# A change to a kernel

A Trainium2 kernel in raw Bass. Each change is traced through the code before it is run; then its result is given, and at the end why.

## The inputs

From the reference program:

~~~python
kernel_name = 'mk_metaformer_d4_conv_nchw512_r4_a529e8'
~~~

The reference program's inputs, by name, type and shape:

~~~text
x: float32 [4, 128, 16, 16]
L0_conv_w_top: float32 [16, 128, 1, 1]
L0_conv_b_top: float32 [16]
L0_conv_w_center: float32 [16, 128, 1, 1]
L0_conv_b_center: float32 [16]
L0_conv_w_bottom: float32 [128, 128, 3, 3]
L0_conv_b_bottom: float32 [128]
L0_conv_w_out: float32 [128, 128, 3, 3]
L0_conv_b_out: float32 [128]
L0_ffn_gate_w: float32 [1, 128, 8]
L0_ffn_experts: float32 [8, 128, 128]
L1_conv_K_w: float32 [49, 128]
L1_conv_K_b: float32 [49]
L1_conv_conv0_w: float32 [128, 128]
L1_conv_conv0_b: float32 [128]
L1_conv_ln_w: float32 [128, 7, 7]
L1_conv_ln_b: float32 [128, 7, 7]
L1_conv_conv1_w: float32 [128, 128]
L1_conv_conv1_b: float32 [128]
L1_ffn_Wg: float32 [128, 8]
L1_ffn_W1: float32 [8, 128, 512]
L1_ffn_W2: float32 [8, 512, 128]
L2_conv_w_offset: float32 [3, 1, 3]
L2_conv_w_deform: float32 [1, 1, 3]
L2_conv_b_deform: float32 [1]
L2_ffn_Wg: float32 [128, 8]
L2_ffn_W1: float32 [8, 128, 512]
L2_ffn_b1: float32 [8, 512]
L2_ffn_W2: float32 [8, 512, 128]
L2_ffn_b2: float32 [8, 128]
L3_conv_conv_w: float32 [128, 1, 1, 1]
L3_conv_scale: float32 [1]
L3_conv_wf: float32 [1]
L3_ffn_w1: float32 [8, 128, 256]
L3_ffn_b1: float32 [8, 256]
L3_ffn_w2: float32 [8, 256, 128]
L3_ffn_b2: float32 [8, 128]
L3_ffn_wg: float32 [128, 8]
L3_ffn_bg: float32 [8]
~~~

## The kernel

This version passes the check below. Parts that the changes do not touch are left out, as marked.

~~~python
from contextlib import ExitStack
import numpy as np
import concourse.bass as bass
from concourse import mybir
F32 = mybir.dt.float32
F32R = mybir.dt.float32r
BF16 = mybir.dt.bfloat16
ALU = mybir.AluOpType
ACT = mybir.ActivationFunctionType
AX = mybir.AxisListType
C = 128
B = 4
SIDE = 16
PIX = SIDE * SIDE
N = B * PIX
HALF = N // 2
# ... lines 17 to 19 left out
E = 8
# ... lines 21 to 29 left out
QF = -(-(1 + 3 * FREQ) // C)
PARAM = {}
for _name, _cols in [
    ("b_bottom", 1), ("b_out", 1), ("b_top", 1), ("b_center", 1), ("w_top", PAB), ("w_center", PAB),
    ("gate_w", E), ("K_w", KK), ("K_b", 1), ("conv0_w", C), ("conv0_b", 1), ("ln_w", KK), ("ln_b", KK),
    ("conv1_w", C), ("conv1_b", C), ("Wg1", E), ("w_offset", 9), ("w_deform", 3), ("b_deform", 1),
    ("Wg2", E), ("L2_b1", E * 4), ("L2_b2", E), ("conv_w", C), ("scale", 1), ("wf", 1),
    ("wg3", E), ("bg3", E), ("L3_b1", E * 2), ("L3_b2", E),
]:
    PARAM[_name] = (sum(c for _, c in PARAM.values()), _cols)
PARAM_COLS = sum(c for _, c in PARAM.values())
CONST = {}
for _name, _cols in [("center", C), ("mean", C), ("eps6", 1), ("eps5", 1), ("ident", C), ("ones", C),
                     ("minus_i", 1), ("shift", 3 * C), ("base", 3 * C)]:
    CONST[_name] = (sum(c for _, c in CONST.values()), _cols)
NORM_CONSTS = CONST["ident"][0]
CONST_COLS = sum(c for _, c in CONST.values())
BLOCKS = 6
UNITS = BLOCKS * E
WIDE = 4 * E
MOE = [
    dict(layer=1, ln=3, q=4, act="Silu", router="Wg1", b1=None, b2=None),
    dict(layer=2, ln=5, q=4, act="Gelu", router="Wg2", b1="L2_b1", b2="L2_b2"),
    dict(layer=3, ln=7, q=2, act="Relu", router="wg3", b1="L3_b1", b2="L3_b2"),
]
START_CLOCK = 7
LAST_COLUMNS = (slice(0, HALF // 2), slice(HALF // 2, HALF))
SLOTS = 4
EARLY = 4
LN_EPS = ["eps6", "eps5"] * 4
SIGNALS = [
# ... lines 61 to 67 stand in the diff
    "bottom_done", "bottom_biased", "bottom_turned", "bottom_ready", "mixed", "mix_added", "mix_hi", "mix_lo",
    "out_conv_done", "x1_ready",
    "gates_done", "expert_out", "expert_kept", "sink_in", "sink_sum", "plan_turned", "plan_ready",
    "gate_ready", "gated", "gated_sum", "pool_gated", "pool_sum",
    "picked", "picked_turned", "combined", "combined_turned", "x2_ready",
    "keys_done", "key_max", "key_exp", "key_diag", "key_turned", "key_ready", "img_turned", "img_ready_act", "img_ready_dve",
    "filt_done", "filt_in", "filt0_done", "stat_in", "stat_sum", "filt_rstd_ln", "filt_rstd", "filt_act", "filt1_done", "filt1_ready",
    "img_freq", "img_freq_kept", "filt_freq", "freq_mult", "img_back", "x3_ready",
    "pooled_in", "offset_done", "pos_ready", "dist_done", "hat_ready", "deform_done", "deform_exp", "x5_ready",
    "alpha_in", "one_added", "sal_done", "sal_rectified", "sal_ready", "sal_sig", "x7_ready",
    "logits_done", "exp_in", "exp_out", "routed", "route_turned", "rows_ready",
    "w_split", "hidden_sums", "hidden", "hidden_hi_act", "hidden_lo", "part_sums", "scaled",
    "state_added", "last_sums", "last_scaled", "last_added",
]
def metaformer(nc, dram, out):
    ctx = ExitStack()
    with ctx:
        def sb(name, shape, dt=F32, scope=ctx):
            return scope.enter_context(nc.sbuf_tensor(name, shape, dt))
        s = {name: ctx.enter_context(nc.semaphore(name)) for name in SIGNALS}
        x = sb("x", [C, N])
        xn = sb("xn", [C, N])
        xh = sb("xh", [C, N], F32R)
        xl = sb("xl", [C, N], F32R)
        sq = sb("sq", [C, N])
        rstd = sb("rstd", [C, N])
        par = sb("par", [C, PARAM_COLS])
        cst = sb("cst", [C, CONST_COLS])
        quiet = sb("quiet", [C, 512], BF16)
        wa = sb("wa", [C, E, 1024])
        dft_x = sb("dft_x", [C, 2, QF * C])
# ... lines 99 to 120 left out
        picked = bot[0:E, :]
        with ExitStack() as scope:
            img_t = sb("img_t", [C, TT, C], scope=scope)
            key_d = sb("key_d", [KK, B, KK], scope=scope)
            keye = sb("keye", [KK, N], scope=scope)
            key_t = sb("key_t", [C, TT, KK], scope=scope)
            filt = sb("filt", [C, 4, B, KK], scope=scope)
            filt_t = sb("filt_t", [KK, B * C], scope=scope)
            img_f = sb("img_f", [C, QF, B * C], scope=scope)
            prod_f = sb("prod_f", [C, QF, B * C], scope=scope)
        with ExitStack() as scope:
            hidh = sb("hidh", [C, 2, 4, 512], F32R, scope)
            hidl = sb("hidl", [C, 2, 4, 512], F32R, scope)
            rows = sb("rows", [E, N], scope=scope)
            scores_all = sb("scores_all", [C, SLOTS, HALF], scope=scope)
            parts = sb("parts", [C, 2, HALF], scope=scope)
            pos = sb("pos", [C, 6, C], scope=scope)
            hat = sb("hat", [C, 6, C], scope=scope)
            spread = sb("spread", [C, 2, C], scope=scope)
            wh_all = sb("wh_all", [C, E, 1024], F32R, scope)
            wl_all = sb("wl_all", [C, E, 1024], F32R, scope)
        fm = sq[:, 0:HALF]
        at = [0]
        def piece(cols, rows=C):
            at[0] += cols
            assert at[0] <= 1024
            return small[0:rows, at[0] - cols:at[0]]
        mx, mx4, mxd, nmx, es, rs = piece(4), piece(1, B), piece(4, B), piece(4), piece(4), piece(4)
        plan, r8, r8b, top8 = piece(64), piece(8), piece(8), piece(8, E)
        pick_w, cnt = piece(64), piece(8)
        kmx, kbias, kes, krs = [piece(4, KK) for _ in range(4)]
# ... lines 152 to 158 stand in the diff
            return par[0:rows, at0:at0 + cols]
        def k(name, rows=C):
            at0, cols = CONST[name]
            return cst[0:rows, at0:at0 + cols]
        ident = k("ident")
        def half(t, h):
            return t[:, h * HALF:(h + 1) * HALF]
        def bank(n, rows=C, cols=512, first=0):
            return ps[0:rows, n, first:first + cols]
        def f32(t):
            return t.bitcast(F32)
        def tiles(t):
            return t.rearrange("p (t e) -> p t e", e=E)
        def over(t, n):
            return t.unsqueeze(2).to_broadcast([t.shape[0], t.shape[1], n])
        def again(t, n):
            return t.unsqueeze(1).to_broadcast([t.shape[0], n, t.shape[1]])
        def inside(t, b):
# ... lines 177 to 182 stand in the diff
            return 2 + h if n < 3 else 5 if (n, h) == (3, 1) else 7
        def work(t, n, h):
            return half(t, h) if n < 4 else t[:, 0:HALF]
        def x_ready(eng, version, h):
            if version == 0:
                eng.wait_ge(s[f"x{h}_loaded"], 16)
            elif version in (4, 6, 8):
                eng.wait_ge(s["state_added"], E * (version - 3 + h))
            else:
                eng.wait_ge(s[f"x{version}_ready"], h + 1)
        def wait_count(eng, name, value):
            if not isinstance(value, int) or value > 0:
                eng.wait_ge(s[name], value)
        def chunks(n):
            return 4 * min(n, WIDE) + 2 * max(n - WIDE, 0)
        def widths(n):
            return 4 if n < WIDE else 2
        def sums_bank(n, f):
            return f if n < WIDE else n % 2 * 2 + f
        def sums_free(n, f):
            if n <= WIDE:
                return chunks(n - 1) + f + 1 if n else 0
            return chunks(n - 2) + (2 if n == WIDE + 1 else 0) + f + 1
        def ends_half(n):
            return n % E == E - 1 and n < 4 * E
        def part_bank(n):
            return 4 + n % 2 if n < 5 * E else (4, 5, 7, 6)[n % 4]
        block = ctx.enter_context(nc.Block())
        @block.sync
        def _(sp):
            def spread_scores(k):
                m, h = divmod(k, 2)
                sp.wait_ge(s["rows_ready"], k + 1)
                sp.dma_start(dram["rows"][m][:, h * HALF:(h + 1) * HALF], half(rows, h)).then_inc(s["rows_stored"], 16)
                sp.wait_ge(s["rows_stored"], 16 * (k + 1))
                for n in range(k * E, (k + 1) * E):
# ... lines 219 to 224 left out
                    sp.dma_start(scores_all[:, slot, :], dram["rows"][m, e:e + 1, h * HALF:(h + 1) * HALF]
                                 .to_broadcast([C, HALF])).then_inc(s[f"scores{slot}_in"], 16)
            sp.dma_start(cst[:, 0:NORM_CONSTS], dram["consts"][:, 0:NORM_CONSTS]).then_inc(s["norm_consts_loaded"], 16)
            for h in range(2):
                sp.dma_start(half(x, h).rearrange("p (b n) -> p b n", b=2),
                             dram["x"][2 * h:2 * h + 2].rearrange("b c n -> c b n")).then_inc(s[f"x{h}_loaded"], 16)
            sp.dma_start(par[:], dram["params"]).then_inc(s["params_loaded"], 16)
            sp.dma_start(w33[:, 0], dram["w_bottom"]).then_inc(s["wb_loaded"], 16)
            sp.dma_start(cst[:, NORM_CONSTS:], dram["consts"][:, NORM_CONSTS:]).then_inc(s["consts_loaded"], 16)
            sp.dma_start(w33[:, 1], dram["w_out"]).then_inc(s["wo_loaded"], 16)
            sp.dma_start(we[:], dram["w_experts"]).then_inc(s["we_loaded"], 16)
            sp.dma_start(wa[:], dram["moe1"]).then_inc(s["moe1_loaded"], 16)
            sp.dma_start(dft_x[:], dram["dft_x"]).then_inc(s["dft_loaded"], 16)
            sp.dma_start(dft_k[:], dram["dft_k"]).then_inc(s["dft_loaded"], 16)
            sp.dma_start(dft_o[:], dram["dft_o"]).then_inc(s["dft_loaded"], 16)
            spread_scores(0)
            spread_scores(1)
            spread_scores(2)
            sp.wait_ge(s["w_split"], 2 * E)
            sp.dma_start(wa[:, :, 0:512], dram["moe3"]).then_inc(s["moe3_loaded"], 16)
            spread_scores(3)
            spread_scores(4)
            spread_scores(5)
            x_ready(sp, 8, 0)
            sp.dma_start(out[0:2].rearrange("b c n -> c b n"),
                         half(x, 0).rearrange("p (b n) -> p b n", b=2)).then_inc(s["stored"], 16)
            sp.wait_ge(s["last_added"], 1)
            sp.dma_start(out[2:3].rearrange("b c n -> c b n"), x[:, 2 * PIX:3 * PIX].unsqueeze(1)).then_inc(s["stored"], 16)
            x_ready(sp, 8, 1)
            sp.dma_start(out[3:4].rearrange("b c n -> c b n"), x[:, 3 * PIX:4 * PIX].unsqueeze(1)).then_inc(s["stored"], 16)
            sp.wait_ge(s["stored"], 48)
# ... lines 256 to 261 stand in the diff
                pool.tensor_copy(hi, src).then_inc(s["pool_step"], 1)
                pool.wait_ge(s["pool_step"], n)
                pool.tensor_tensor(lo, src, f32(hi), ALU.subtract).then_inc(done, 1)
            pool.wait_ge(s["wb_loaded"], 16)
            split(w33h[:, 0], w33l[:, 0], w33[:, 0], s["wb_split"], 1)
            pool.wait_ge(s["wo_loaded"], 16)
            split(w33h[:, 1], w33l[:, 1], w33[:, 1], s["wo_split"], 2)
            pool.wait_ge(s["we_loaded"], 16)
            split(weh[:], wel[:], we[:], s["we_split"], 3)
            gated = wb[:, POOL_T:TT]
            pool.wait_ge(s["expert_kept"], 2 * TT)
            pool.wait_ge(s["gate_ready"], 1)
            for t in range(POOL_T, TT):
                tile = wb[:, t, :].rearrange("p (e c) -> p e c", c=C)
                pool.tensor_tensor(tile, tile, over(gate[:, t * E:(t + 1) * E], C), ALU.mult).then_inc(s["pool_gated"], 1)
            pool.wait_ge(s["pool_gated"], TT - POOL_T)
            for i, w in enumerate((4 * C, 2 * C)):
                pool.tensor_tensor(gated[:, :, 0:w], gated[:, :, 0:w], gated[:, :, w:2 * w], ALU.add).then_inc(s["pool_sum"], 1)
                pool.wait_ge(s["pool_sum"], i + 1)
            pool.tensor_tensor(sq.rearrange("p (t c) -> p t c", c=C)[:, POOL_T:TT, :], gated[:, :, 0:C],
                               gated[:, :, C:2 * C], ALU.add).then_inc(s["pool_sum"], 1)
            def split_expert(e, w):
                pool.tensor_copy(wh_all[:, e, 0:w], wa[:, e, 0:w])
                pool.drain()
                for first in range(0, w, 512):
                    cols = slice(first, first + 512)
                    last = pool.tensor_tensor(wl_all[:, e, cols], wa[:, e, cols], f32(wh_all[:, e, cols]), ALU.subtract)
                last.then_inc(s["w_split"], 1)
            def add_part(n):
                h = n // E % 2
                if ends_half(n):
                    pool.wait_ge(s["state_added"], n + 1)
                    return
# ... lines 295 to 300 stand in the diff
                split_expert(e, 1024)
            pool.wait_ge(s["norm_lo"], 6)
            for n in range(E):
                for e in range(EARLY + 2 * n, min(EARLY + 2 * n + 2, E)):
                    split_expert(e, 1024)
                add_part(n)
# ... lines 307 to 318 stand in the diff
                add_part(n)
        @block.tensor
        def _(pe):
            def mm3(o, wh, wl, xhi, xlo, start=True, stop=True):
                pe.matmul(o, wh, xhi, start=start, stop=False)
                pe.matmul(o, wl, xhi, start=False, stop=False)
                return pe.matmul(o, wh, xlo, start=False, stop=stop)
            def center(n, h):
                x_ready(pe, n, h)
                pe.matmul(bank(center_bank(n, h)), k("center"), half(x, h), start=True, stop=True).then_inc(s["centered"], 1)
            def variance(n, h):
                pe.wait_ge(s["squared"], seq(n, h))
                pe.matmul(bank(variance_bank(n, h)), k("mean"), work(sq, n, h), start=True, stop=True).then_inc(s["variance"], 1)
            def norm(n, halves=(0, 1)):
                for h in halves:
                    center(n, h)
                for h in halves:
                    variance(n, h)
            def keep_clock(n, b):
                for _ in range(n):
                    pe.matmul(bank(b), quiet[:, 0:C], quiet[:], start=True, stop=True)
            pe.wait_ge(s["quiet_zero"], 1)
            keep_clock(START_CLOCK, 7)
            pe.wait_ge(s["norm_consts_loaded"], 16)
            norm(0)
            pe.wait_ge(s["params_loaded"], 16)
            for h in range(2):
                pe.wait_ge(s["normed"], h + 1)
                window = xp[:, 2 * h:2 * h + 2, 1:1 + SIDE, 1:1 + SIDE]
                for w, b0 in (("w_top", 0), ("w_center", 2)):
                    pe.matmul(bank(b0 + h, PAB), p(w), window, start=True, stop=True).then_inc(s["proj_done"], 1)
# ... lines 350 to 399 left out
            conv33(0, xph, xpl, s["norm_hi"], s["norm_lo"], 0, s["bottom_done"],
                   between={**{(0, 4 + b): lambda b=b: scores(b) for b in range(B)}, (1, 0): turn_max, (1, 1): spread_max,
                            (1, 3): lambda: turn_bottom(0), (1, 5): lambda: sum_exp(0), (1, 6): lambda: mix(0)})
            def gates(h):
                pe.wait_ge(s["normed"], 3 + h)
# ... lines 405 to 410 left out
            conv33(1, xph, xpl, s["mix_hi"], s["mix_lo"], 0, s["out_conv_done"],
                   between={(0, 2): lambda: turn_bottom(1), (0, 3): lambda: sum_exp(1), (0, 4): lambda: mix(1),
                            (1, 2): lambda: center(1, 0), (1, 4): lambda: variance(1, 0)})
# ... lines 414 to 416 left out
            pe.wait_ge(s["norm_hi"], 4)
            pe.wait_ge(s["norm_lo"], 4)
# ... lines 419 to 458 left out
            for h in range(2):
                pe.wait_ge(s["normed"], 5 + h)
# ... lines 461 to 523 left out
            def logits(kb):
                m, h = divmod(kb, 2)
                pe.wait_ge(s["normed"], seq(MOE[m]["ln"], h))
                if kb == 1:
                    pe.wait_ge(s["exp_in"], 1)
                for t in range(4):
                    last = pe.matmul(bank(7, cols=E, first=t * E), half(xn, h)[:, t * C:(t + 1) * C], p(MOE[m]["router"]),
                                     start=True, stop=True)
                last.then_inc(s["logits_done"], 1)
            def turn_route(kb):
                h = kb % 2
                pe.wait_ge(s["routed"], kb + 1)
                if kb == 1:
                    pe.wait_ge(s["rows_ready"], 1)
                for t in range(4):
                    last = pe.transpose(bank(6 if kb < 2 else 7, E, C, t * C), wgt[:, (4 * h + t) * E:(4 * h + t + 1) * E], ident)
                last.then_inc(s["route_turned"], 1)
            def front(n, chunks_of=None):
# ... lines 542 to 544 left out
                for f in range(q_n) if chunks_of is None else chunks_of:
                    if f == 0:
                        if e == 0:
                            pe.wait_ge(s["norm_hi"], 4 + kb + 1)
                            pe.wait_ge(s["norm_lo"], 4 + kb + 1)
# ... lines 550 to 554 left out
            def part_free(n):
                if n == 0:
                    pe.wait_ge(s["normed"], seq(3, 1))
# ... lines 558 to 607 left out
            def offsets(h):
                pe.wait_ge(s["pooled_in"], h + 1)
                pe.wait_ge(s["normed"], seq(4, h))
# ... lines 611 to 629 left out
            logits(0)
            front(0)
            logits(1)
            for n in range(E):
                first_half(n)
                second_half(n)
                if n == 0:
                    turn_route(0)
                elif n == 3:
                    turn_route(1)
            for kb in (1, 2):
                nx = kb + 1
                hh = nx % 2
                for j in range(E):
                    first_half(kb * E + j)
                    if j == 0:
                        center(4, hh)
                    elif j == 4:
                        variance(5, hh)
                    elif j == 5:
                        logits(nx)
                    elif j == 7:
                        turn_route(nx)
                    second_half(kb * E + j)
                    if j == 0:
                        if kb >= 2:
                            pe.wait_ge(s["rows_ready"], kb + 1)
                        variance(4, hh)
                    elif j == 1:
                        offsets(hh)
                    elif j == 2:
                        deform(hh)
                    elif j == 3:
                        center(5, hh)
            for j in range(E):
                first_half(3 * E + j)
# ... lines 666 to 684 stand in the diff
                    pe.wait_ge(s["rows_ready"], 5)
                    variance(6, 1)
                elif j == 4:
                    variance(7, 1)
                elif j == 5:
                    logits(5)
                elif j == 7:
                    turn_route(5)
                second_half(4 * E + j)
                if j == 0:
                    center(6, 1)
                elif j == 2:
                    saliency(1)
                elif j == 3:
                    center(7, 1)
            for j in range(E - 1):
                first_half(5 * E + j)
                second_half(5 * E + j)
            last_back()
        @block.scalar
        def _(act):
            def square(n, h):
                act.wait_ge(s["centered"], seq(n, h))
                act.activation(work(sq, n, h), bank(center_bank(n, h)), ACT.Square).then_inc(s["squared"], 1)
# ... lines 709 to 716 stand in the diff
            def norm(n, split=None):
                if n == 0:
                    act.wait_ge(s["norm_consts_loaded"], 16)
                    act.preload_act_table_set("natural_log_exp_and_others")
                if n == 1:
                    for h in range(2):
                        square(n, h)
                        inverse_root(n, h)
                        high_part(n, h)
                else:
                    for h in range(2):
                        square(n, h)
                    for h in range(2):
                        inverse_root(n, h)
            norm(0)
            for h in range(2):
                act.wait_ge(s["normed"], h + 1)
                act.activation(xph[:, 2 * h:2 * h + 2].rearrange("p b y x -> p (b y x)"),
                               xp[:, 2 * h:2 * h + 2].rearrange("p b y x -> p (b y x)"), ACT.Copy).then_inc(s["norm_hi"], 1)
            for h in range(2):
                act.wait_ge(s["proj_done"], 2 * h + 1)
                act.activation(half(top, h), bank(h, PAB), ACT.Identity, bias=p("b_top", PAB)).then_inc(s["top_ready"], 1)
            def bottom_bias(h):
                act.wait_ge(s["bottom_done"], h + 1)
                act.activation(half(bot, h), bank(4 + h), ACT.Identity, bias=p("b_bottom")).then_inc(s["bottom_biased"], 1)
            bottom_bias(0)
            for b in range(B):
                act.wait_ge(s["neg_max"], 1)
                act.activation(expo[:, b].rearrange("p j n -> p (j n)"), bank(b), ACT.Exp, bias=nmx[:, b:b + 1],
                               accum_out=es[:, b:b + 1]).then_inc(s["exp_done"], 1)
            def mix_high(h):
# ... lines 748 to 766 left out
            for b in range(B):
                if b % 2 == 0:
                    act.wait_ge(s["key_max"], b // 2 + 1)
                act.activation(keye[:, b * PIX:(b + 1) * PIX], bank(4 + b // 2, KK, PIX, b % 2 * PIX), ACT.Exp,
                               bias=kbias[:, b:b + 1], accum_out=kes[:, b:b + 1]).then_inc(s["key_exp"], 1)
# ... lines 772 to 774 left out
            for q in range(QF):
                act.wait_ge(s["img_freq"], q + 1)
                act.activation(img_f[:, q, :], bank(q % 4), ACT.Copy).then_inc(s["img_freq_kept"], 1)
                if q == 2:
                    act.wait_ge(s["stat_sum"], 2)
                    act.activation(st, bank(7, cols=B, first=B), ACT.Ln, bias=k("eps5"), scale=1.0 / (C * KK)).then_inc(s["filt_rstd_ln"], 1)
                    act.wait_ge(s["filt_rstd_ln"], 1)
                    act.activation(st, st, ACT.Exp, scale=-0.5).then_inc(s["filt_rstd"], 1)
            def hidden(n, f):
# ... lines 784 to 786 left out
                bias = p(spec["b1"])[:, e * q_n + f:e * q_n + f + 1] if spec["b1"] else 0.0
# ... lines 788 to 791 left out
                act.activation(hidh[:, n % 2, f, :], sums, func, bias=bias).then_inc(s["hidden_hi_act"], 1)
                act.activation(sums, sums, func, bias=bias).then_inc(s["hidden"], 1)
            def route_exp(kb):
                h = kb % 2
                act.wait_ge(s["exp_in"], kb + 1)
                act.activation(ew[:, 32 * h:32 * h + 32], lg2[:, 32 * h:32 * h + 32], ACT.Exp).then_inc(s["exp_out"], 1)
            def route_tanh(kb):
                h = kb % 2
                act.wait_ge(s["exp_in"], kb + 1)
                act.activation(ew[:, 32 * h:32 * h + 32], lg2[:, 32 * h:32 * h + 32], ACT.Tanh, scale=0.5).then_inc(s["exp_out"], 1)
            def hats(h, b):
                act.wait_ge(s["pos_ready"], 2 * h + b + 1)
                seg = pos[:, 3 * b:3 * b + 3, :].rearrange("p a c -> p (a c)")
                act.activation(seg, seg, ACT.Abs, bias=k("minus_i")).then_inc(s["dist_done"], 1)
                act.wait_ge(s["dist_done"], 2 * h + b + 1)
                act.activation(hat[:, 3 * b:3 * b + 3, :].rearrange("p a c -> p (a c)"), seg, ACT.Relu,
                               bias=1.0, scale=-1.0).then_inc(s["hat_ready"], 1)
            def gate_tanh(h):
                act.wait_ge(s["deform_done"], h + 1)
                act.activation(gate4[:, 2 * h:2 * h + 2], bank(6, cols=2), ACT.Tanh, bias=half_b,
                               scale=0.5).then_inc(s["deform_exp"], 1)
            def rectify(h):
                act.wait_ge(s["sal_done"], h + 1)
                act.activation(fm, bank(7), ACT.Relu).then_inc(s["sal_rectified"], 1)
            def saliency_tanh(h):
                act.wait_ge(s["sal_ready"], h + 1)
                act.activation(fm, fm, ACT.Tanh, scale=half_scale).then_inc(s["sal_sig"], 1)
            norm(3)
            for h in range(2):
                high_part(3, h)
            act.preload_act_table_set("silu_and_others")
            for n in range(E + 1):
                for f in range(4):
                    hidden(n, f)
# ... lines 826 to 853 stand in the diff
            for j in range(1, E):
                for f in range(4):
# ... lines 856 to 874 stand in the diff
            for j in range(0, E + 1):
                for f in range(2):
                    hidden(4 * E + j, f)
                    if (j, f) == (1, 1):
                        square(6, 1)
                    elif (j, f) == (2, 0):
                        inverse_root(6, 1)
                    elif (j, f) == (2, 1):
                        act.preload_act_table_set("exp_and_others")
                    elif (j, f) == (3, 0):
                        rectify(1)
                    elif (j, f) == (3, 1):
                        saliency_tanh(1)
                    elif (j, f) == (4, 1):
                        square(7, 1)
                    elif (j, f) == (5, 0):
                        act.preload_act_table_set("natural_log_exp_and_others")
                        inverse_root(7, 1)
                    elif (j, f) == (5, 1):
                        high_part(7, 1)
                    elif (j, f) == (6, 1):
                        route_exp(5)
            for n in range(5 * E + 1, UNITS):
                for f in range(2):
                    hidden(n, f)
        @block.vector
        def _(dve):
            steps = [0]
            def step(ins):
                steps[0] += 1
                ins.then_inc(s["dve_step"], 1)
                dve.wait_ge(s["dve_step"], steps[0])
            def norm(n):
                for h in range(2):
                    norm_half(n, h)
            def norm_half(n, h):
                dve.wait_ge(s["rstd"], seq(n, h))
                centered = bank(center_bank(n, h))
                if n == 0:
                    dve.wait_ge(s["borders_zero"], 1)
                    dve.tensor_tensor(xp[:, 2 * h:2 * h + 2, 1:1 + SIDE, 1:1 + SIDE],
                                      centered.rearrange("p (b y x) -> p b y x", b=2, y=SIDE),
                                      half(rstd, h).rearrange("p (b y x) -> p b y x", b=2, y=SIDE),
                                      ALU.mult).then_inc(s["normed"], 1)
                else:
                    dve.tensor_tensor(half(xn, h), centered, work(rstd, n, h), ALU.mult).then_inc(s["normed"], 1)
            def norm_low(n, h, count):
                dve.wait_ge(s["norm_hi"], count)
                dve.wait_ge(s["normed"], seq(n, h))
                dve.tensor_tensor(half(xl, h), half(xn, h), f32(half(xh, h)), ALU.subtract).then_inc(s["norm_lo"], 1)
            norm(0)
            for h in range(2):
                dve.wait_ge(s["norm_hi"], h + 1)
                dve.wait_ge(s["normed"], h + 1)
                seg = [t[:, 2 * h:2 * h + 2].rearrange("p b y x -> p (b y x)") for t in (xpl, xp, xph)]
                dve.tensor_tensor(seg[0], seg[1], f32(seg[2]), ALU.subtract).then_inc(s["norm_lo"], 1)
            dve.wait_ge(s["params_loaded"], 16)
            for h in range(2):
                dve.wait_ge(s["proj_done"], 2 * h + 2)
                dve.tensor_scalar(half(cen, h), bank(2 + h, PAB), p("b_center", PAB), None, ALU.add).then_inc(s["center_ready"], 1)
            shifts = k("shift").rearrange("p (d i) -> p d i", d=3)
            woff = p("w_offset")
            def shift_weights(j):
                step(dve.tensor_scalar(shiftw[:, j, :], shifts[:, 0, :], woff[:, 3 * j:3 * j + 1], None, ALU.mult))
                for d in range(1, 3):
                    step(dve.scalar_tensor_tensor(shiftw[:, j, :], shifts[:, d, :], woff[:, 3 * j + d:3 * j + d + 1],
                                                  shiftw[:, j, :], ALU.mult, ALU.add))
            dve.wait_ge(s["consts_loaded"], 16)
            for b in range(B):
                dve.wait_ge(s["scores_done"], b + 1)
                dve.tensor_reduce(mx[:, b:b + 1], bank(b), AX.X, ALU.max).then_inc(s["score_max"], 1)
# ... lines 946 to 970 left out
            step(dve.tensor_scalar(half_wf, p("wf"), -0.5, None, ALU.mult))
            step(dve.tensor_scalar(rest_wf, p("wf"), -0.5, 1.0, ALU.mult, ALU.add))
            step(dve.tensor_scalar(half_scale, p("scale"), 0.5, None, ALU.mult))
            step(dve.memset(pair, -BIG))
            step(dve.tensor_scalar(half_b, p("b_deform"), 0.5, None, ALU.mult))
# ... lines 976 to 1159 left out
            def pool_sums(n, h):
                dve.wait_ge(s["normed"], seq(n, h))
# ... lines 1162 to 1186 left out
            def add_rest(h):
                dve.tensor_scalar(half(x, h), half(x, h), rest_wf, None, ALU.add).then_inc(s["one_added"], 1)
# ... lines 1189 to 1191 left out
            def saliency_half(h):
                dve.wait_ge(s["sal_sig"], h + 1)
                dve.wait_ge(s["one_added"], h + 1)
                dve.scalar_tensor_tensor(half(x, h), fm, half_wf, half(x, h), ALU.mult, ALU.add).then_inc(s["x7_ready"], 1)
# ... lines 1196 to 1215 left out
            route_start(0)
            route_pick(0)
            for f in range(4):
                low(0, f)
                if f == 1:
                    route_end(0)
            for f in range(4):
                low(1, f)
                if f == 0:
                    route_start(1)
            keep_rows(0)
            route_pick(1)
            for f in range(4):
                low(2, f)
                if f == 1:
                    route_end(1)
            scale(0)
            scale(1)
            for n in range(3, E + 1):
                for f in range(4):
                    if f == 3:
                        scale(n - 1)
                    low(n, f)
                if n == 5:
                    keep_rows(1)
            for kb in (1, 2):
                nx = kb + 1
                hh = nx % 2
                for j in range(1, E + 1):
                    n = kb * E + j
                    for f in range(4):
# ... lines 1247 to 1279 stand in the diff
            for j in range(1, E + 1):
                n = 3 * E + j
                for f in range(widths(n)):
# ... lines 1283 to 1313 stand in the diff
                for f in range(2):
                    if (j, f) == (2, 1):
                        norm_half(6, 1)
                        pool_sums(6, 1)
                        saliency_inputs(1)
                    if f == 1:
                        scale(n - 1)
                    if (j, f) == (3, 1):
                        threshold(1)
                        add_rest(1)
                    elif (j, f) == (6, 1):
                        norm_low(7, 1, 4 + 6)
                    low(n, f)
                    if (j, f) == (3, 1):
                        saliency_half(1)
                    elif (j, f) == (5, 1):
                        norm_half(7, 1)
                    elif (j, f) == (6, 1):
                        route_start(5)
                        route_pick(5)
                    elif (j, f) == (7, 0):
                        route_end(5)
                    elif (j, f) == (8, 0):
                        keep_rows(5)
            low(5 * E + 1, 0)
            low(5 * E + 1, 1)
            for n in range(5 * E + 2, UNITS):
                for f in range(2):
                    low(n, f)
                scale(n - 2)
            scale(UNITS - 2)
            finish(UNITS - 1)
def constants():
    cols = {
        "center": np.eye(C) - 1.0 / C, "mean": np.full((C, C), 1.0 / C), "ident": np.eye(C), "ones": np.ones((C, C)),
# ... lines 1349 to 1414 left out
def kernel(**inputs):
# ... lines 1416 to 1424 left out
    dram["rows"] = nc.dram_tensor("rows_scratch", (len(MOE), E, N), F32, kind="Internal").ap()
# ... lines 1426 to 1429 left out
~~~

## The check

Each version is built for the chip and then run in the instruction-level simulator with its race detector on. The run must end, and the outputs must be finite and agree with the reference within bounds. A version can fail by a data race, a semaphore race, a deadlock, NaN or inf, wrong values, a read of memory that it has not written, or a refusal by the build. The simulator fills memory that was never written with NaN and refuses most reads of bytes that still belong to an earlier tile.

## Change 1, to the kernel above

~~~diff
--- before.py
+++ after.py
@@ -61,7 +61,7 @@
     "x0_loaded", "x1_loaded", "params_loaded", "norm_consts_loaded", "consts_loaded", "wb_loaded", "wo_loaded", "we_loaded", "dft_loaded", "rows_stored", "scores0_in", "scores1_in", "scores2_in", "scores3_in",
     "moe1_loaded", "moe2_loaded", "moe3_loaded", "stored",
     "borders_zero", "quiet_zero", "wb_split", "wo_split", "we_split", "pool_step",
-    "centered", "squared", "variance", "log_var", "rstd", "normed", "norm_hi", "norm_lo",
+    "centered", "squared", "variance", "log_var", "exponent", "var_kept", "rstd", "normed", "norm_hi", "norm_lo",
     "dve_step",
     "proj_done", "top_ready", "center_ready", "scores_done", "score_max", "max_turned", "max_diag", "max_spread",
     "neg_max", "exp_done", "exp_summed", "exp_recip",
@@ -152,7 +152,7 @@
         st = piece(4)
         pool4, wpool, gate4 = piece(4), piece(12), piece(4)
         lg, lg2, ew, oh1, oh2, wgt, rem, tops, pair, m8 = [piece(64) for _ in range(9)] + [piece(8)]
-        half_wf, rest_wf, half_b, half_scale = [piece(1) for _ in range(4)]
+        half_wf, rest_wf, half_b, half_scale, minus_half = [piece(1) for _ in range(5)]
         gate, share = oh1, oh2
         def p(name, rows=C):
             at0, cols = PARAM[name]
@@ -177,6 +177,8 @@
             return t[:, b, 1:1 + SIDE, 1:1 + SIDE]
         def seq(n, h):
             return 2 * n + h + 1 if n < 4 else 4 * (n // 2) + 2 * h + n % 2 + 1
+        def pool_roots(n, h):
+            return 2 * (n // 2 - 2) + 2 * h + n % 2 + 1
         def center_bank(n, h):
             return h if n < 3 else 4 if (n, h) == (3, 1) else 6
         def variance_bank(n, h):
@@ -256,6 +258,7 @@
         @block.gpsimd
         def _(pool):
             pool.memset(quiet[:], 0.0).then_inc(s["quiet_zero"], 1)
+            pool.memset(minus_half[:], -0.5).then_inc(s["exponent"], 1)
             pool.memset(xp[:], 0.0).then_inc(s["borders_zero"], 1)
             pool.memset(yp[:], 0.0).then_inc(s["borders_zero"], 1)
             def split(hi, lo, src, done, n):
@@ -295,6 +298,11 @@
                 wait_count(pool, "state_added", n)
                 pool.wait_ge(s["scaled"], n + 1)
                 pool.tensor_tensor(half(x, h), half(x, h), parts[:, n % 2, :], ALU.add).then_inc(s["state_added"], 1)
+            def inverse_root(n, h):
+                pool.wait_ge(s["exponent"], 1)
+                pool.wait_ge(s["var_kept"], pool_roots(n, h))
+                r = work(rstd, n, h)
+                pool.tensor_tensor(r, r, minus_half[:, 0:1].to_broadcast([C, HALF]), ALU.pow).then_inc(s["rstd"], 1)
             pool.wait_ge(s["filt_act"], 1)
             pool.wait_ge(s["moe1_loaded"], 16)
             for e in range(EARLY):
@@ -307,12 +315,24 @@
             pool.wait_ge(s["moe2_loaded"], 16)
             for n in range(E, 2 * E):
                 add_part(n)
+                if n % E == 0:
+                    inverse_root(4, 0)
                 pool.wait_ge(s["part_sums"], n + 1)
                 split_expert(n % E, 1024)
+                if n % E == 3:
+                    inverse_root(5, 0)
             for n in range(2 * E, 3 * E):
                 add_part(n)
+                if n % E == 0:
+                    inverse_root(4, 1)
+                elif n % E == 3:
+                    inverse_root(5, 1)
             for n in range(3 * E, 4 * E):
                 add_part(n)
+                if n % E == 0:
+                    inverse_root(6, 0)
+                elif n % E == 3:
+                    inverse_root(7, 0)
                 pool.wait_ge(s["moe3_loaded"], 16)
                 split_expert(n % E, 512)
             for n in range(4 * E, UNITS - 1):
@@ -666,19 +686,19 @@
                 if j == 0:
                     center(6, 0)
                 elif j == 3:
-                    variance(7, 0)
-                elif j == 4:
-                    logits(4)
-                elif j == 6:
-                    turn_route(4)
+                    center(7, 0)
                 second_half(3 * E + j)
                 if j == 0:
                     pe.wait_ge(s["rows_ready"], 4)
                     variance(6, 0)
                 elif j == 1:
                     saliency(0)
-                elif j == 2:
-                    center(7, 0)
+                elif j == 3:
+                    variance(7, 0)
+                elif j == 4:
+                    logits(4)
+                elif j == 6:
+                    turn_route(4)
             for j in range(E):
                 first_half(4 * E + j)
                 if j == 1:
@@ -709,8 +729,12 @@
             def inverse_root(n, h):
                 act.wait_ge(s["variance"], seq(n, h))
                 act.activation(work(rstd, n, h), bank(variance_bank(n, h)), ACT.Ln, bias=k(LN_EPS[n])).then_inc(s["log_var"], 1)
-                act.wait_ge(s["log_var"], seq(n, h))
+                act.wait_ge(s["log_var"], seq(n, h) if n < 4 else seq(n, h) - pool_roots(7, 0))
                 act.activation(work(rstd, n, h), work(rstd, n, h), ACT.Exp, scale=-0.5).then_inc(s["rstd"], 1)
+            def keep_variance(n, h):
+                act.wait_ge(s["variance"], seq(n, h))
+                act.wait_ge(s["normed"], seq(n, h) - 1)
+                act.activation(work(rstd, n, h), bank(variance_bank(n, h)), ACT.Identity, bias=k(LN_EPS[n])).then_inc(s["var_kept"], 1)
             def high_part(n, h):
                 act.wait_ge(s["normed"], seq(n, h))
                 act.activation(half(xh, h), half(xn, h), ACT.Copy).then_inc(s["norm_hi"], 1)
@@ -826,28 +850,27 @@
                     if n < 2 and f == 1:
                         route_tanh(n)
             for kb in (1, 2):
-                own = "silu_and_others" if kb == 1 else "gelu_and_others"
                 hh = (kb + 1) % 2
                 for j in range(1, E + 1):
                     for f in range(4):
                         hidden(kb * E + j, f)
                         if (j, f) == (1, 1):
                             square(4, hh)
-                        elif (j, f) in ((1, 3), (5, 1)):
-                            act.preload_act_table_set("natural_log_exp_and_others")
-                            inverse_root(4 if j == 1 else 5, hh)
-                            act.preload_act_table_set(own)
-                        elif (j, f) == (2, 3):
+                        elif (j, f) == (2, 0):
+                            keep_variance(4, hh)
+                        elif (j, f) == (3, 1):
                             hats(hh, 0)
-                        elif (j, f) == (3, 0):
+                        elif (j, f) == (3, 2):
                             hats(hh, 1)
-                        elif (j, f) == (3, 1):
+                        elif (j, f) == (4, 0):
                             gate_tanh(hh)
-                        elif (j, f) == (4, 3):
+                        elif (j, f) == (5, 0):
                             square(5, hh)
                         elif (j, f) == (5, 2):
+                            keep_variance(5, hh)
+                        elif (j, f) == (6, 0):
                             high_part(5, hh)
-                        elif (j, f) == (6, 1):
+                        elif (j, f) == (7, 0):
                             route_tanh(kb + 1)
                         elif (j, f) == (7, 3) and kb == 1:
                             act.preload_act_table_set("gelu_and_others")
@@ -856,19 +879,19 @@
                     hidden(3 * E + j, f)
                     if (j, f) == (1, 1):
                         square(6, 0)
-                    elif (j, f) in ((1, 3), (4, 1)):
-                        act.preload_act_table_set("natural_log_exp_and_others")
-                        inverse_root(6 if j == 1 else 7, 0)
-                        act.preload_act_table_set("gelu_and_others")
-                    elif (j, f) == (2, 1):
+                    elif (j, f) == (2, 0):
+                        keep_variance(6, 0)
+                    elif (j, f) == (3, 0):
                         rectify(0)
-                    elif (j, f) == (2, 2):
+                    elif (j, f) == (3, 2):
                         saliency_tanh(0)
-                    elif (j, f) == (3, 3):
+                    elif (j, f) == (4, 2):
                         square(7, 0)
-                    elif (j, f) == (4, 2):
+                    elif (j, f) == (5, 0):
+                        keep_variance(7, 0)
+                    elif (j, f) == (5, 2):
                         high_part(7, 0)
-                    elif (j, f) == (5, 1):
+                    elif (j, f) == (6, 2):
                         route_tanh(4)
                     elif (j, f) == (7, 3):
                         act.preload_act_table_set("natural_log_exp_and_others")
@@ -1247,33 +1270,32 @@
                         if f == 3:
                             scale(n - 1)
                         low(n, f)
-                        if (j, f) == (1, 3):
+                        if (j, f) == (2, 1):
                             norm_half(4, hh)
                             pool_sums(4, hh)
                             offset_inputs(hh)
-                        elif (j, f) == (2, 0):
+                        elif (j, f) == (2, 2):
                             deform_inputs(hh)
-                        elif (j, f) == (2, 1):
+                        elif (j, f) == (2, 3):
                             positions(hh, 0)
-                        elif (j, f) == (2, 2):
+                        elif (j, f) == (3, 0):
                             positions(hh, 1)
-                        elif (j, f) == (3, 1):
+                        elif (j, f) == (4, 0):
                             gate_half(hh)
-                        elif (j, f) == (5, 1):
+                        elif (j, f) == (5, 3):
                             norm_half(5, hh)
-                        elif (j, f) == (5, 2):
+                        elif (j, f) == (6, 1):
                             norm_low(5, hh, 4 + nx + 1)
-                        elif (j, f) == (5, 3):
+                        elif (j, f) == (6, 2):
                             route_start(nx)
-                        elif (j, f) == (6, 0):
+                        elif (j, f) == (6, 3):
                             route_pick(nx)
-                        elif (j, f) == (6, 2):
+                        elif (j, f) == (7, 1):
                             route_exps(nx)
-                        elif (j, f) == (6, 3):
+                        elif (j, f) == (7, 2):
                             route_softmax(nx)
-                        elif (j, f) == (7, 0):
                             route_two(nx)
-                        elif (j, f) == (7, 1):
+                        elif (j, f) == (7, 3):
                             route_shares(nx)
                         elif (j, f) == (8, 1):
                             keep_rows(nx)
@@ -1283,31 +1305,31 @@
                     if f == widths(n) - 1:
                         scale(n - 1)
                     low(n, f)
-                    if (j, f) == (1, 3):
+                    if (j, f) == (2, 1):
                         norm_half(6, 0)
                         pool_sums(6, 0)
                         saliency_inputs(0)
-                    elif (j, f) == (2, 0):
+                    elif (j, f) == (2, 3):
                         add_rest(0)
-                    elif (j, f) == (2, 1):
+                    elif (j, f) == (3, 1):
                         threshold(0)
-                    elif (j, f) == (2, 2):
+                    elif (j, f) == (3, 3):
                         saliency_half(0)
-                    elif (j, f) == (4, 1):
+                    elif (j, f) == (5, 1):
                         norm_half(7, 0)
-                    elif (j, f) == (4, 2):
+                    elif (j, f) == (5, 3):
                         norm_low(7, 0, 4 + 5)
-                    elif (j, f) == (4, 3):
+                    elif (j, f) == (6, 0):
                         route_start(4)
-                    elif (j, f) == (5, 0):
+                    elif (j, f) == (6, 1):
                         route_pick(4)
-                    elif (j, f) == (5, 2):
+                    elif (j, f) == (6, 3):
                         route_exps(4)
-                    elif (j, f) == (5, 3):
+                    elif (j, f) == (7, 0):
                         route_two(4)
-                    elif (j, f) == (6, 0):
+                    elif (j, f) == (7, 1):
                         route_shares(4)
-                    elif (j, f) == (7, 1):
+                    elif (j, f) == (7, 3):
                         keep_rows(4)
             for j in range(1, E + 1):
                 n = 4 * E + j
~~~

### Trace

1. The diff, hunk by hunk:
- Semaphores `exponent` and `var_kept` are added.
- `minus_half` is one more column of `small`.
- `pool_roots(n, h)` is a new counter.
- GpSimd memsets `minus_half`.
- GpSimd gains `inverse_root`, an in-place power on `rstd[:, 0:HALF]`, which increments `rstd`.
- GpSimd calls it in the loops for n = 8..15, 16..23 and 24..31.
- TensorE moves `center(7,0)`, `variance(7,0)`, `logits(4)` and `turn_route(4)`.
- ScalarE: the `log_var` target changes for n >= 4, and `keep_variance` writes `rstd` and increments `var_kept`.
- The ScalarE and VectorE schedules of blocks 1 to 3 move later.

2. Space of `minus_half`. The printed pieces add up as 21 + 88 + 72 + 16 + 4 + 20 + 584 + 4 = 809 columns, and one more makes 810. `assert at[0] <= 1024` closes it.

3. Who writes `minus_half`? `pool.memset(minus_half[:], -0.5).then_inc(s["exponent"], 1)` does, and every use waits for `exponent` at 1. The operands are fp32 in SBUF, on an engine that may access SBUF. The broadcast is a zero step in the free dimension and dim 0 stays at 128 partitions. The Trainium skill does not say whether GpSimd takes `pow`, so a small risk of refusal remains.

4. Values. ScalarE stores variance + eps through Identity, and GpSimd raises it to -0.5. That equals exp(-0.5 ln(variance + eps)). The arithmetic is sound if the accesses are ordered.

5. Order of `rstd` increments, from `seq`. For n < 4 the values are 1..8. Then (4,0)=9, (5,0)=10, (4,1)=11, (5,1)=12, (6,0)=13, (7,0)=14, (6,1)=15, (7,1)=16. GpSimd now gives 9..14 and ScalarE gives 15 and 16. Can ScalarE give 15 before GpSimd gives 14? ScalarE's `inverse_root(6,1)` waits for variance 15. `variance(6, 1)` on TensorE follows `pe.wait_ge(s["rows_ready"], 5)`, and the VectorE work behind that comes after `norm_half(7, 0)`, which waits for `rstd` 14. The two engines' increments are ordered by that chain.

6. First trip, (4,0). `keep_variance(4,0)` waits for `variance` 9 and `normed` 8, so the readers of the earlier `rstd` are done. It then makes `var_kept` 1. GpSimd waits for `pool_roots(4,0)` = 2*(2-2)+0+0+1 = 1. VectorE's `norm_half(4,0)` waits for `rstd` 9. This trip is ordered: ScalarE write, GpSimd read and write, VectorE read.

7. Could this trip lock up? GpSimd reaches it after `add_part(8)`, which needs `scaled` 9. `scale(8)` runs at (j, f) = (1, 3), ahead of `norm_half(4, hh)` at (2, 1). ScalarE keeps the variance after `hidden(10, 0)`. No printed wait among these needs GpSimd's root, so there is no cycle in the printed lines; the bodies of `first_half`, `second_half` and `hidden` are partly left out.

8. Middle trips. `pool_roots(5,0)` = 0+0+1+1 = 2, `pool_roots(4,1)` = 0+2+0+1 = 3, `pool_roots(5,1)` = 0+2+1+1 = 4. ScalarE's kept variances come in that order, so the real counts are 2, 3 and 4. `keep_variance(5,0)` waits for `normed` 9, (4,1) for 10 and (5,1) for 11, so no slot is overwritten before its VectorE read. These trips close.

9. Last trips. ScalarE's fifth and sixth kept variances are (6,0) and (7,0), which make `var_kept` 5 and 6. `pool_roots(6,0)` = 2*(3-2)+0+0+1 = 3, and `pool_roots(7,0)` = 2+0+1+1 = 4. Both targets are two short: (6,0) has the same target as (4,1), and (7,0) the same as (5,1).

10. Does another wait hold GpSimd's root of (6,0) until the variance is there? At n = 24 GpSimd runs `add_part(24)`: it waits for `state_added` 24 and `scaled` 25. `scale(24)` is called on VectorE at j = 1, f = 3, before `low(25, 3)`. `keep_variance(6, 0)` is at (2, 0) on ScalarE, after `hidden(26, 0)`. Nothing in `scaled` 25 waits for it. `var_kept` is already at least 3, since VectorE's `norm_half(5,1)` earlier needed `rstd` 12 and so the fourth kept variance. GpSimd is free to start its power on `rstd[:, 0:HALF]`.

11. Is the opposite order held, so that the ScalarE write always follows the power? `keep_variance(6,0)` waits for `variance` 13 and `normed` 12. `variance(6, 0)` waits for `rows_ready` 4 and `squared` 13. `normed` 12 is (5,1), which precedes the new root. None of these needs `rstd` 13. GpSimd's next increment of `state_added`, for part 25, comes after the power in program order, but it gates only later parts, not `hidden(26, 0)` or variance 13. The engines run independently, as the Trainium skill's architecture page states, and only semaphores order them.

12. So ScalarE's Identity write and GpSimd's read and write of the same 512 columns have no order. Moreover GpSimd gives `rstd` 13 early, so VectorE's `norm_half(6, 0)` at (2, 1) can also read `rstd` while ScalarE writes it. On a schedule where the stale power finishes first, the value used is the -0.5 power of the old reciprocal root, which is wrong too.

13. The moved TensorE lines: `center(7,0)` before `second_half(27)` and `variance(7,0)` after it are issued in that order, and the ScalarE square at (4, 2) sits before the keep at (5, 0). No earlier fault appears here than the one in step 12.

14. The `log_var` target. ScalarE's remaining late roots are (6,1) and (7,1), so after eight early logs the ninth and tenth increments are theirs. The new wait for (6,1) is 15 - `pool_roots(7,0)` = 15 - 4 = 11. Right after its Ln the count is 9, and the only engine that increments it is the one that waits. ScalarE would stop there for ever. This is a certain hang, but it stands in block 4, after the unordered accesses of block 3.

15. Weighing. The one formula fails in two places. The `var_kept` wait of (6,0) is met two counts early, so GpSimd and ScalarE touch `rstd[:, 0:HALF]` with no order on every schedule; this comes in block 3. The `log_var` wait of 11 hangs ScalarE in block 4. With the race detector on, the first failure expected is the data race on `rstd`; the hang ranks second and a refusal of `pow` a distant third.

Verdict before the run: it fails with a data race (chance of passing: 2 in 100).

### Result

The version failed with a data race.

~~~text
RaceCondition: Single-core race (core 0)
WRITE(rstd) without proper synchronization with prior op WRITE(rstd) which is Pool instruction #96, but this WRITE is only synchronized with Pool instructions through #94.
Prior Instruction I-372 :  PL TensorTensor wait:S[var_kept]>=3 out=[dt.float32@rstd_set:[[1024, 128], [1, 512]]] in=[dt.float32@rstd_set:[[1024, 128], [1, 512]], dt.float32@small_set+809:[[1024, 128], [0, 512]]] op=AluOpType.pow  update:S[rstd]++1
Current Instruction I-3018 : ACT Activation wait:S[normed]>=12 out=[dt.float32@rstd_set:[[1024, 128], [1, 512]]] in=[dt.float32@ps_set+3584:[[4096, 128], [1, 512]], dt.float32@cst_set+256:[[1283, 128], [1, 1]], 1, 0] func=ActivationFunctionType.Identity  update:S[var_kept]++1
~~~

## Trying a fix

Steps 9 to 12 found this: I-372 is the Pool power of `inverse_root(6, 0)`, which waits for `var_kept` 3 where the fifth kept variance is meant, and I-3018 is the Identity write of `keep_variance(6, 0)`. The pair of norms 4 and 5 makes four counts, so `pool_roots` needs 4, not 2.

~~~diff
--- before.py
+++ after.py
@@ -179,5 +179,5 @@
             return 2 * n + h + 1 if n < 4 else 4 * (n // 2) + 2 * h + n % 2 + 1
         def pool_roots(n, h):
-            return 2 * (n // 2 - 2) + 2 * h + n % 2 + 1
+            return 4 * (n // 2 - 2) + 2 * h + n % 2 + 1
         def center_bank(n, h):
             return h if n < 3 else 4 if (n, h) == (3, 1) else 6
~~~

The six targets become 1 to 6, one for each kept variance in order, so every power follows its write. The same line mends step 14: `pool_roots(7, 0)` is 6, and the late `log_var` targets are 15 - 6 = 9 and 16 - 6 = 10, the real counts. GpSimd now truly waits in block 3, as it already did in blocks 1 and 2. The remaining risk is a lock-up through left-out bodies or a fault among the moved calls. Chance of passing: 85 in 100.

The patched version passed the check.

The pass confirms the one-line cure: each power of GpSimd now waits for its own kept variance, and nothing of the change is given up. It adds no more order than the in-place root needs. The run shows no lock-up in the left-out bodies under the simulator; the patched version was not run on a chip.

## Why change 1 failed

The deciding rule is the message's: a write must be synchronized with a prior write of another engine to the same memory. A wait for at least a count that earlier increments have already met gives no order after the work behind a later increment.

Before the change ScalarE alone wrote `rstd` in these norms, with the `log_var` wait between its Ln and its Exp. A chip could give wrong values too: the Trainium skill's architecture page calls unsynced concurrent access to the same memory a real hazard, and the power could take the old `rstd`.

The trace in hindsight. The forecast before the first run was right, by the right cause. Step 9 decided it: targets 3 and 4 where the counts are 5 and 6.

Step 12 is false in "the value used is the -0.5 power of the old reciprocal root": if the Identity write lands after the power and before the VectorE read, the value is variance + eps. Its claim that `norm_half(6, 0)` can read while ScalarE writes is not shown either: `low(26, 1)` runs first, and if its left-out body waits for `hidden(26, 1)`, which ScalarE issues after the keep, the read comes after the write.

Steps 7, 11 and 13 rest partly on left-out bodies. For step 11 the message settles it, with synchronization only through #94. For steps 7 and 13 the pass of the patched version bears them out in the simulator.

The offset 809 of `minus_half` confirms step 2, and the built I-372 settles the `pow` doubt of step 3.

Step 14's hang was never reached. By arithmetic it stands: 15 - 4 = 11 against a count of 9. The patched version lacks it, since 15 - 6 = 9.

To carry over. When work moves to another engine behind a new counting semaphore, tabulate the helper's target for every call against the increments in order, and check each other line that uses the same helper as an offset.
